# A change to a kernel

A Trainium2 kernel in raw Bass. Each change is traced through the code before it is run; then its result is given, and at the end why.

## The inputs

From the reference program:

~~~python
kernel_name = 'mk_xattn_ffn_d1_seqx_r4_c6ec25'
~~~

The reference program's inputs, by name, type and shape:

~~~text
x: float32 [16, 128, 256]
ctx_1024: float32 [16, 128, 256]
L0_xattn_wqg: float32 [256]
L0_xattn_bqg: float32 [256]
L0_xattn_wkg: float32 [256]
L0_xattn_bkg: float32 [256]
L0_xattn_wvg: float32 [256]
L0_xattn_bvg: float32 [256]
L0_xattn_wql: float32 [256]
L0_xattn_bql: float32 [256]
L0_xattn_wkl: float32 [256]
L0_xattn_bkl: float32 [256]
L0_xattn_wvl: float32 [256]
L0_xattn_bvl: float32 [256]
L0_xattn_wp: float32 [256]
L0_xattn_bp: float32 [256]
L0_ffn_gate_w: float32 [256, 8]
L0_ffn_w1: float32 [8, 256, 1024]
L0_ffn_b1: float32 [8, 1024]
L0_ffn_w2: float32 [8, 1024, 256]
L0_ffn_b2: float32 [8, 256]
~~~

## The kernel

This version passes the check below. Parts that the changes do not touch are left out, as marked.

~~~python
from contextlib import ExitStack
import concourse.bass as bass
from concourse import mybir
ALU = mybir.AluOpType
ACT = mybir.ActivationFunctionType
AX = mybir.AxisListType
F32 = mybir.dt.float32
I32 = mybir.dt.int32
BF16 = mybir.dt.bfloat16
F16 = mybir.dt.float16
P = 128
EPS = 1e-5
BIG = 3.0e38
def after(eng, sem, value):
    if not isinstance(value, int) or value > 0:
        eng.wait_ge(sem, value)
def run_steps(eng, first, last, steady, step):
    begin, end = steady
    for i in range(first, begin):
        step(i, i)
    with eng.Fori(0, (end - begin) // 2) as pair:
        for u in (begin, begin + 1):
            step(pair * 2 + u, u)
    for i in range(end, last):
        step(i, i)
def xattn_moe_kernel(nc, x, ctx_in, wqg, bqg, wkg, bkg, wvg, bvg, wql, bql, wkl, bkl, wvl, bvl, wp, bp,
                     gate_w, w1, b1, w2, b2, out):
    T, _, D = x.shape
    E, _, F = w1.shape
    C = D // P
    FC = F // P
    NH = 4
    HD = D // NH
    TOKENS = T * P
    NB = 2 * TOKENS // P + E - 1
    ROWS = TOKENS + P
    SCALE = float(D) ** -0.5
    XSCALE = 256.0
    WSCALE = 2.0 ** 14
    GROUPS = 4
    TG = T // GROUPS
    xn_dram = nc.dram_tensor("xn_rows", (ROWS, D + E), F32, kind="Internal").ap()
    acc_dram = nc.dram_tensor("acc_rows", (ROWS, D), F32, kind="Internal").ap()
    out_rows = out.rearrange("b s d -> (b s) d")
    with ExitStack() as ctx:
        def sb(name, shape, dt=F32):
            return ctx.enter_context(nc.sbuf_tensor(name, shape, dt))
        def sem(name):
            return ctx.enter_context(nc.semaphore(name))
        W1 = sb("W1", [P, E, C, 2, F], F16)
        W2 = sb("W2", [P, E, FC, D])
        W1in = W2[:, :, :, :].rearrange("p e c d -> p e (c d)")\
            .rearrange("p e (c f) -> p e c f", f=F)
# ... lines 54 to 58 left out
        X = sb("X", [P, T, D])
        XW = X[:, :, :].rearrange("p t d -> p (t d)").bitcast(F16)\
            .rearrange("p (n c r f) -> p n c r f", n=2, c=C, r=2)
        CX = sb("CX", [P, 2, NH, 2, HD])
        def carver(whole):
            used = [0]
            def piece(*shape):
                n = 1
                for s in shape:
                    n *= s
                a = whole[:, used[0]:used[0] + n]
                used[0] += n
                names = "abcd"[:len(shape)]
                return a.rearrange(f"p ({' '.join(names)}) -> p {' '.join(names)}", **dict(zip(names, shape)))
            return piece
# ... lines 74 to 77 left out
        QW = att(2, D)
        QB = att(2, D)
        KW = att(2, D)
        KB = att(2, D)
        BP = att(D)
        ident = sb("ident", [P, P])
        ones = sb("ones", [P, P], BF16)
        ones32 = sb("ones32", [P, P])
        notri = sb("notri", [P, P], BF16)
        vrows = sb("vrows", [NH * 2 + C, P])
        vcols = sb("vcols", [P, NH * 2 + C])
        b2rows = sb("b2rows", [E, D])
        b2rest = sb("b2rest", [E, D])
        b2part = sb("b2part", [E, 3, D], BF16)
        b1rows = sb("b1rows", [E * FC, P])
        b1T = sb("b1T", [P, E * FC])
        GW = sb("GW", [P, C, E])
        half = sb("half", [P, 1])
# ... lines 96 to 102 left out
        nmax = sb("nmax", [P, 2, 4])
        ex = att(2, 4, HD)
        pr = att(2, 4, HD)
        rsum = sb("rsum", [P, 2, 4])
        rinv = sb("rinv", [P, 2, 4])
        rw = sb("rw", [P, 2, 4])
        squares = att(F // 2)[:, :].bitcast(BF16)
        aT = att(C, P)
        vT = att(2, NH, P)
        xn = sb("xn", [P, 2, D])
        xnT = sb("xnT", [P, C, P])
        iotaE = sb("iotaE", [P, E])
        iotaB = sb("iotaB", [P, NB])
# ... lines 116 to 149 left out
        V = rout(2 * T * NB // 2)[:, :].bitcast(F16).rearrange("p (t b) -> p t b", b=NB)
        ohR = rout(2 * T * P // 2)[:, :].bitcast(F16).rearrange("p (t s) -> p t s", s=P)
        tv = sb("tv", [P, NB])
        row_of = sb("row_of", [P, NB], I32)
        w_of = sb("w_of", [P, 2])
        gix = sb("gix", [P, 2], I32)
        six = sb("six", [P, 2], I32)
        XG = exs(2, D + E)
        XT = exs(2 * C * P)[:, :].bitcast(F16).rearrange("p (n r c t) -> p n r c t", n=2, r=2, c=C)
        hb = exs(FC, P)
        hT = exs(2, FC, P)
        Y = exs(2, D)
        B2 = sb("B2", [3, E, D], BF16)
        ones3 = sb("ones3", [3, P], BF16)
        ps = [ctx.enter_context(nc.psum_tensor(f"bank{n}", [P, 512], F32)) for n in range(8)]
        pS = [ps[n][:, 0:4 * HD].rearrange("p (c g e) -> p c g e", c=C, g=2) for n in range(2)]
        pCT = [ps[n][:, :].rearrange("p (h n) -> p h n", h=NH) for n in (2, 7)]
        pAT = ps[3][:, 0:D].rearrange("p (c d) -> p c d", c=C)
        pO = ps[4][:, 0:D]
        pXT = ps[5][:, 0:D].rearrange("p (c n) -> p c n", c=C)
        pL = ps[6][:, 0:T * E].rearrange("p (t e) -> p t e", e=E)
        pMisc = ps[6][:, T * E:3 * T * E]
        pTok = ps[7][:, 0:NB]
        pHT = [[ps[2 * n + m][:, :].rearrange("p (c n) -> p c n", n=P) for m in range(2)] for n in range(2)]
        pY = [ps[4][:, 0:D], ps[5][:, 0:D]]
        pGT = ps[6][:, 0:D].rearrange("p (c n) -> p c n", c=C)
        x_in = [sem(f"x_in{g}") for g in range(GROUPS)]
        c_in = [sem(f"c_in{n}") for n in range(2)]
        kc_in, qc_in, bp_in, v_in, w_in = sem("kc_in"), sem("qc_in"), sem("bp_in"), sem("v_in"), sem("w_in")
        b2_in, b2_cut, b2_placed = sem("b2_in"), sem("b2_cut"), sem("b2_placed")
        w1s_in = [sem(f"w1s_in{n}") for n in range(2)]
        zero_out = sem("zero_out")
        xn_out = [sem(f"xn_out{n}") for n in range(2)]
        x1_out = sem("x1_out")
        acc_in = [sem(f"acc_in{g}") for g in range(2 * GROUPS)]
        res_out = sem("res_out")
        made = sem("made")
        zeroed = sem("zeroed")
        kscaled = sem("kscaled")
        vtr, vcopied = sem("vtr"), sem("vcopied")
        w1_in = [sem(f"w1_in{n}") for n in range(2)]
        sq_ok, sqsum_ok, wsum_ok, wpow_ok, scale_step, scale_ok = (
            sem("sq_ok"), sem("sqsum_ok"), sem("wsum_ok"), sem("wpow_ok"), sem("scale_step"), sem("scale_ok"))
        high_ok, low_ok = sem("high_ok"), sem("low_ok")
        st1a, st1, rsa, rs_ok = sem("st1a"), sem("st1"), sem("rsa"), sem("rs_ok")
        qmul, q_ok, kmul, k_ok, xb_ok = sem("qmul"), sem("q_ok"), sem("kmul"), sem("k_ok"), sem("xb_ok")
        s_ok, max_ok, exp_ok, inv_ok, rw_ok, pr_ok = (sem("s_ok"), sem("max_ok"), sem("exp_ok"), sem("inv_ok"),
                                                      sem("rw_ok"), sem("pr_ok"))
        ct_ok, vt_ok, at_ok, as_ok, o_ok = sem("ct_ok"), sem("vt_ok"), sem("at_ok"), sem("as_ok"), sem("o_ok")
        x1_ok, st2a, st2, xn_ok = sem("x1_ok"), sem("st2a"), sem("st2"), sem("xn_ok")
        xt_ok, xts_ok, l_ok = sem("xt_ok"), sem("xts_ok"), sem("l_ok")
        waited_pool, waited_dve = sem("waited_pool"), sem("waited_dve")
        route = sem("route")
        gap_ok, gate_exp = sem("gap_ok"), sem("gate_exp")
        mask_ok, rank_ok = sem("mask_ok"), sem("rank_ok")
        expert_ok = sem("expert_ok")
        w_ok, ohb_ok, ohr_ok, table_mm, tok_ok = sem("w_ok"), sem("ohb_ok"), sem("ohr_ok"), sem("table_mm"), sem("tok_ok")
        comb_mul, comb_ok, comb_out, v_ok = sem("comb_mul"), sem("comb_ok"), sem("comb_out"), sem("v_ok")
        gix_ok, six_ok = sem("gix_ok"), sem("six_ok")
        xg_ok = [sem(f"xg_ok{n}") for n in range(2)]
        got_w, xh_ok = sem("got_w"), sem("xh_ok")
# ... lines 211 to 213 left out
        MADE = 15
        RS_FIRST = -3
        A_FIRST, A_LAST = -4, T + 5
        STEADY = (4, 10)
        B_LAST = NB + 2
        B_FROM, B_TO = 3, NB - 2
        B_TO -= (B_TO - B_FROM) % 2
        B_STEADY = (B_FROM, B_TO)
        def tile_on(i):
            return not isinstance(i, int) or 0 <= i < T
        SQ, SCALES = 2, 2 + E
        CUT = SCALES + 2
        def expert_on(i, u, start):
            return start <= u < start + E
        def block_on(i):
            return not isinstance(i, int) or 0 <= i < NB
        def group_loaded(eng, sems, t):
            if isinstance(t, int):
                eng.wait_ge(sems[t // TG], 16)
            else:
                for s in sems:
                    eng.wait_ge(s, 16)
        block = ctx.enter_context(nc.Block())
        @block.sync
        def _(sp):
            def load_group(dst, src, g, s):
                sp.dma_start(dst[:, g * TG:(g + 1) * TG, :],
                             src[g * TG:(g + 1) * TG].rearrange("t p d -> p t d")).then_inc(s, 16)
            def load_ctx(t, n):
                for r in range(2):
                    sp.dma_start(CX[:, n, :, r, :], ctx_in[bass.ds(t, 1)].rearrange("a p (h e) -> p (a h) e", e=HD))\
                      .then_inc(c_in[n], 16)
            load_group(X, x, 0, x_in[0])
            load_ctx(0, 0)
            for dst, srcs in ((KW, (wkg, wkl)), (KB, (bkg, bkl))):
                for n, src in enumerate(srcs):
                    sp.dma_start(dst[:, n, :], src.partition_broadcast(P)).then_inc(kc_in, 16)
            load_ctx(1, 1)
            load_group(X, x, 1, x_in[1])
            sp.dma_start(BP[:, :], bp.partition_broadcast(P)).then_inc(bp_in, 16)
            for g in range(2, GROUPS):
                load_group(X, x, g, x_in[g])
            sp.wait_ge(zeroed, 1)
            sp.dma_start(xn_dram[TOKENS:ROWS, :], pr.rearrange("p n a d -> p (n a d)")[:, 0:D + E]).then_inc(zero_out, 16)
            sp.dma_start(acc_dram[TOKENS:ROWS, :], pr[:, 0].rearrange("p a d -> p (a d)")).then_inc(zero_out, 16)
            def tiles(i, u):
                t = i + 4
                if tile_on(t) and not (isinstance(t, int) and t < 2):
                    sp.wait_ge(k_ok, t - 1)
                    sp.wait_ge(ct_ok, t - 1)
                    load_ctx(t, u % 2)
                t = i - 1
                if tile_on(t):
                    sp.wait_ge(x1_ok, t + 1)
                    sp.dma_start(acc_dram[bass.ds(t * P, P), :], X[:, bass.ds(t, 1), :].rearrange("p a d -> p (a d)"))\
                      .then_inc(x1_out, 16)
                t, n = i - 2, u % 2
                if tile_on(t):
                    sp.wait_ge(xn_ok, t + 1)
                    sp.dma_start(xn_dram[bass.ds(t * P, P), 0:D], xn[:, n, :]).then_inc(xn_out[n], 16)
                e = i + 4
                if isinstance(e, int) and 0 <= e < E:
# ... lines 276 to 287 left out
            def stage(b, n):
                if block_on(b):
                    e = sp.value_load(expert[0:1, bass.ds(b, 1)], min_val=0, max_val=E - 1)
                    after(sp, h_ok, 2 * (b - 1))
                    if isinstance(b, int) and b == 1:
                        sp.wait_ge(xg_ok[0], 16)
                    sp.dma_start(XW[:, n], W1[:, bass.ds(e, 1)].rearrange("p a c r f -> p (a c) r f"))\
                      .then_inc(w1s_in[n], 16)
            run_steps(sp, 0, NB, B_STEADY, lambda i, u: stage(i, u % 2))
            TH = TG // 2
# ... lines 298 to 304 left out
        def _(pool):
            for dst, srcs in ((QW, (wqg, wql)), (QB, (bqg, bql))):
                for n, src in enumerate(srcs):
                    pool.dma_start(dst[:, n, :], src.partition_broadcast(P)).then_inc(qc_in, 16)
            pool.memset(pr, 0.0).then_inc(zeroed, 1)
            pool.memset(half[:, :], -0.5).then_inc(made, 1)
            pool.memset(eps[:, :], EPS).then_inc(made, 1)
            pool.memset(ident[:, :], 0.0).then_inc(made, 1)
            pool.memset(ones[:, :], 1.0).then_inc(made, 1)
            pool.memset(ones32[:, :], 1.0).then_inc(made, 1)
            pool.wait_ge(made, 5)
            pool.affine_select(out=ident[:, :], in_=ident[:, :], compare_op=ALU.not_equal, fill=1.0, base=0,
                               pattern=[[-1, P]], channel_multiplier=1).then_inc(made, 1)
            pool.memset(notri[:, :], 0.0).then_inc(zeroed, 1)
# ... lines 319 to 338 left out
            def attention(i, u):
                t, t2, r = i + 3, i - 2, (u + 1) % 2
                if tile_on(t) or tile_on(t2):
                    ln = slice(0 if tile_on(t) else 1, 2 if tile_on(t2) else 1)
                    var, inv = mv[:, r, ln, 1:2], rs[:, r, ln].rearrange("p (l o) -> p l o", o=1)
                    cols = [P, ln.stop - ln.start, 1]
                    if tile_on(t):
                        after(pool, q_ok, t - 1)
                        pool.wait_ge(st1, t + 1)
                    if tile_on(t2):
                        after(pool, xn_ok, t2 - 1)
                        pool.wait_ge(st2, t2 + 1)
                    pool.tensor_tensor(inv, var, eps[:, :].rearrange("p (l o) -> p l o", o=1).broadcast_to(cols), ALU.add)\
                        .then_inc(rsa, 1)
                    pool.wait_ge(rsa, i + (1 - RS_FIRST))
                    pool.tensor_tensor(inv, inv, half[:, :].rearrange("p (l o) -> p l o", o=1).broadcast_to(cols), ALU.pow)\
                        .then_inc(rs_ok, 1)
                t, n = i + 2, u % 2
                if tile_on(t):
                    pool.wait_ge(c_in[n], 16 * (t - n) + 32)
                    pool.wait_ge(kscaled, 2)
                    after(pool, s_ok, t - 1)
                    c = CX[:, n].rearrange("p h g e -> p g h e")
                    pool.tensor_tensor(k[:, n].rearrange("p g (h e) -> p g h e", e=HD), c,
                                       KW.rearrange("p g (h e) -> p g h e", e=HD), ALU.mult).then_inc(kmul, 1)
                    pool.wait_ge(kmul, t + 1)
                    pool.tensor_tensor(k[:, n], k[:, n], KB[:, :, :], ALU.add).then_inc(k_ok, 1)
                t = i
                if tile_on(t):
                    xt = X[:, bass.ds(t, 1), :].rearrange("p a d -> p (a d)")
                    pool.wait_ge(q_ok, t + 1)
                    pool.wait_ge(bp_in, 16)
                    pool.tensor_tensor(xt, xt, BP[:, :], ALU.add).then_inc(xb_ok, 1)
                if u == SCALES + 1:
                    pool.wait_ge(wsum_ok, 1)
                    pool.tensor_tensor(w1pow2[:, :], w1sum[:, :], half[:, :].broadcast_to([P, E]), ALU.pow).then_inc(wpow_ok, 1)
            run_steps(pool, A_FIRST, A_LAST, STEADY, attention)
            def by_expert(a):
                return a.rearrange("p (t o) -> p t o", o=1).broadcast_to([P, T, E])
# ... lines 378 to 391 left out
            def experts(i, u):
                b, n = i + 2, u % 2
                if block_on(b):
                    after(pool, xg_ok[n], 8 * (b - n))
                    pool.tensor_copy(gix[:, n:n + 1], row_of[:, bass.ds(b, 1)]).then_inc(gix_ok, 1)
                    pool.wait_ge(xn_out[1], 16 * (T // 2))
                    pool.wait_ge(gix_ok, b + 1)
                    after(pool, gt_ok, b - 1)
                    after(pool, got_w, b - 1)
                    pool.sem_inc(waited_pool, 1)
                    pool.indirect_dma_start(out=XG[:, n, :], out_offset=None, in_=xn_dram,
                                            in_offset=bass.IndirectOffsetOnAxis(ap=gix[:, n:n + 1], axis=0))\
                        .then_inc(xg_ok[n], 16)
                b, n = i - 2, u % 2
                if block_on(b):
                    after(pool, added, 16 * b)
                    pool.tensor_copy(six[:, n:n + 1], row_of[:, bass.ds(b, 1)]).then_inc(six_ok, 1)
                    pool.wait_ge(x1_out, 16 * T)
                    pool.wait_ge(six_ok, b + 1)
                    pool.wait_ge(ys_ok, b + 1)
                    pool.sem_inc(waited_pool, 1)
                    pool.indirect_dma_start(out=acc_dram,
                                            out_offset=bass.IndirectOffsetOnAxis(ap=six[:, n:n + 1], axis=0),
                                            in_=Y[:, n, :], in_offset=None, compute_op=ALU.add,
                                            bounds_check=ROWS - 1, oob_is_err=True).then_inc(added, 16)
            run_steps(pool, -2, B_LAST, B_STEADY, experts)
        @block.scalar
        def _(act):
            act.wait_ge(kc_in, 16 * 4)
            for r, (wv, bv) in enumerate(((wvg, bvg), (wvl, bvl))):
                for m, src in enumerate((wv, bv)):
                    act.dma_start(vrows[m * NH:(m + 1) * NH, r * HD:(r + 1) * HD], src.rearrange("(h e) -> h e", e=HD))\
                       .then_inc(v_in, 16)
            act.dma_start(vrows[2 * NH:2 * NH + C, :], wp.rearrange("(c p) -> c p", p=P)).then_inc(v_in, 16)
            act.dma_start(b1rows[:, :], b1.rearrange("e (c p) -> (e c) p", p=P)).then_inc(v_in, 16)
            act.dma_start(GW[:, :, :], gate_w.rearrange("(c p) e -> p c e", p=P)).then_inc(v_in, 16)
            act.dma_start(b2rows[:, :], b2).then_inc(b2_in, 16)
            act.wait_ge(vtr, 2)
            act.activation(vcols[:, :], pMisc[:, 0:2 * NH + C], ACT.Copy).then_inc(vcopied, 1)
            act.activation(b1T[:, :], pMisc[:, 64:64 + E * FC], ACT.Copy).then_inc(vcopied, 1)
            act.wait_ge(vcopied, 2)
            act.activation(vcols[:, 2 * NH:], vcols[:, 2 * NH:], ACT.Copy, scale=2.0).then_inc(vcopied, 1)
            def attention(i, u):
                t = i - 1
                if tile_on(t):
                    act.wait_ge(at_ok, t + 1)
                    after(act, o_ok, t)
                    act.activation(aT, pAT, ACT.Copy).then_inc(as_ok, 1)
                t, n = i, u % 2
                if tile_on(t):
                    act.wait_ge(max_ok, t + 1)
                    after(act, pr_ok, t - 1)
                    for a in range(4):
                        act.activation(ex[:, n, a, :], pS[n][:, a // 2, a % 2, :], ACT.Exp, bias=nmax[:, n, a:a + 1],
                                       accum_out=rsum[:, n, a:a + 1]).then_inc(exp_ok, 1)
                t = i - 3
                if tile_on(t):
                    act.wait_ge(xt_ok, t + 1)
                    after(act, l_ok, t)
                    act.activation(xnT[:, :, :], pXT, ACT.Copy).then_inc(xts_ok, 1)
                t, n = i + 1, (u + 1) % 2
                if tile_on(t):
                    act.wait_ge(ct_ok, t + 1)
                    after(act, o_ok, t - 1)
                    for h in range(NH):
                        act.activation(vT[:, n, h, :], pCT[n][:, h, :], ACT.Identity,
                                       bias=vcols[:, NH + h:NH + h + 1], scale=vcols[:, h:h + 1]).then_inc(vt_ok, 1)
                e, n = i - SQ, (u - SQ) % 2
                if expert_on(i, u, SQ):
                    act.wait_ge(w1_in[n], 8 * (e - n) + 16)
                    for c in range(C):
                        after(act, sq_ok, C * e + c)
                        act.activation(squares, W1in[:, bass.ds(e, 1), c, :].rearrange("p a f -> p (a f)"), ACT.Square,
                                       accum_out=w1sq[:, bass.ds(e, 1), c]).then_inc(sq_ok, 1)
                if expert_on(i, u, CUT):
                    e = i - CUT
                    act.wait_ge(scale_ok, 2)
                    for c in range(C):
                        act.activation(W1[:, bass.ds(e, 1), c, 0, :].rearrange("p a f -> p (a f)"),
                                       W1in[:, bass.ds(e, 1), c, :].rearrange("p a f -> p (a f)"), ACT.Copy,
                                       scale=w1scale[:, bass.ds(e, 1)]).then_inc(high_ok, 1)
            run_steps(act, A_FIRST, A_LAST, STEADY, attention)
            act.wait_ge(b2_cut, 5)
            for r in range(3):
                act.dma_start(B2[r:r + 1, :, :], b2part[:, r, :]).then_inc(b2_placed, 16)
            act.wait_ge(gap_ok, 1)
            act.activation(ew, sel, ACT.Exp).then_inc(gate_exp, 1)
            def experts(i, u):
                b, n = i + 1, (u + 1) % 2
                if block_on(b):
                    act.wait_ge(gt_ok, b + 1)
                    after(act, h_ok, 2 * (b - 1))
                    act.activation(XT[:, n, 0], pGT, ACT.Copy, scale=XSCALE).then_inc(xh_ok, 1)
                b, n = i, u % 2
                if block_on(b):
                    after(act, y_ok, b - 1)
                    for m in range(2):
                        act.wait_ge(hb_ok, 2 * b + (m + 1))
                        act.activation(hT[:, n, 4 * m:4 * m + 4, :], hb[:, 4 * m:4 * m + 4, :], ACT.Gelu)\
                           .then_inc(gelu_ok, 1)
            run_steps(act, -1, B_LAST, B_STEADY, experts)
            TH = TG // 2
# ... lines 494 to 499 left out
        def _(dve):
            def attention(i, u):
                t, n = i, u % 2
                if tile_on(t):
                    dve.wait_ge(s_ok, t + 1)
                    after(dve, exp_ok, 4 * (t - 1))
                    dve.tensor_reduce(nmax[:, n, :], pS[n].rearrange("p c g e -> p (c g) e"), AX.X, ALU.max,
                                      negate=True).then_inc(max_ok, 1)
                if u == A_FIRST + 2:
                    dve.wait_ge(kc_in, 16 * 4)
                    dve.tensor_scalar(KW[:, :, :], KW[:, :, :], SCALE, None, ALU.mult).then_inc(kscaled, 1)
                    dve.tensor_scalar(KB[:, :, :], KB[:, :, :], SCALE, None, ALU.mult).then_inc(kscaled, 1)
                tq, ts, n = i + 2, i + 4, u % 2
                if tile_on(tq):
                    xb = X[:, bass.ds(tq, 1), :].broadcast_to([P, 2, D])
                    dve.wait_ge(rs_ok, tq + 1)
                    dve.wait_ge(qc_in, 16 * 4)
                    after(dve, q_ok, tq)
                    dve.scalar_tensor_tensor(out=qu, in0=xb, scalar=mv[:, n, 0, 0:1], in1=QW,
                                             op0=ALU.subtract, op1=ALU.mult).then_inc(qmul, 1)
                if tile_on(ts):
                    group_loaded(dve, x_in, ts)
                    after(dve, st1, ts)
                    dve.sem_inc(waited_dve, 1)
                    dve.bn_stats(st6[:, 0, :], X[:, bass.ds(ts, 1), :].rearrange("p a d -> p (a d)")).then_inc(st1a, 1)
                if tile_on(tq):
                    after(dve, s_ok, tq - 1)
                    dve.wait_ge(qmul, tq + 1)
                    dve.scalar_tensor_tensor(out=q[:, n], in0=qu, scalar=rs[:, n, 0:1],
                                             in1=QB, op0=ALU.mult, op1=ALU.add).then_inc(q_ok, 1)
                if tile_on(ts):
                    dve.wait_ge(st1a, ts + 1)
                    after(dve, qmul, ts - 1)
# ... lines 533 to 535 left out
                if u == SCALES + 1:
                    dve.wait_ge(sqsum_ok, 1)
                    dve.tensor_scalar(w1sum[:, :], pMisc[:, 0:E], 1e-30, None, ALU.max).then_inc(wsum_ok, 1)
                if u == SCALES + 2:
                    dve.wait_ge(wpow_ok, 1)
# ... lines 541 to 543 left out
                    dve.tensor_scalar(undone, power, -1.0, float(0x7F000000), ALU.mult, ALU.add).then_inc(scale_step, 1)
                    dve.tensor_scalar(w1scale[:, :], w1pow2[:, :], WSCALE, None, ALU.mult).then_inc(scale_ok, 1)
                    dve.wait_ge(scale_step, 2)
                    dve.tensor_scalar(h_unscale[:, :], h_unscale[:, :], 1.0 / (WSCALE * XSCALE), None, ALU.mult)\
                       .then_inc(scale_ok, 1)
                t = i
                if tile_on(t):
                    dve.wait_ge(exp_ok, 4 * (t + 1))
                    dve.reciprocal(rinv[:, n, :], rsum[:, n, :]).then_inc(inv_ok, 1)
                tn = i - 2
                if tile_on(tn):
                    dve.wait_ge(rs_ok, tn + (3 - RS_FIRST))
                    after(dve, xn_out[n], 8 * (tn - n))
                    after(dve, xt_ok, tn - 1)
                    dve.tensor_scalar(xn[:, n, :], X[:, bass.ds(tn, 1), :].rearrange("p a d -> p (a d)"),
                                      mv[:, (u + 1) % 2, 1, 0:1], rs[:, (u + 1) % 2, 1:2], ALU.subtract, ALU.mult)\
                       .then_inc(xn_ok, 1)
                if tile_on(t):
                    dve.wait_ge(inv_ok, t + 1)
                    dve.wait_ge(vcopied, 3)
                    dve.tensor_tensor(rw[:, n, :].rearrange("p (c g) -> p c g", c=C),
                                      rinv[:, n, :].rearrange("p (c g) -> p c g", c=C),
                                      vcols[:, 2 * NH:].rearrange("p (c o) -> p c o", o=1).broadcast_to([P, C, 2]),
                                      ALU.mult).then_inc(rw_ok, 1)
                    dve.wait_ge(rw_ok, t + 1)
                    after(dve, at_ok, t - 1)
                    dve.wait_ge(zero_out, 32)
                    dve.tensor_tensor(pr[:, n], ex[:, n],
                                      rw[:, n, :].rearrange("p (a b) -> p a b", b=1).broadcast_to([P, 4, HD]),
                                      ALU.mult).then_inc(pr_ok, 1)
                t, n = i - 1, u % 2
                if tile_on(t):
                    xt = X[:, bass.ds(t, 1), :].rearrange("p a d -> p (a d)")
                    dve.wait_ge(xb_ok, t + 1)
                    dve.wait_ge(o_ok, t + 1)
                    dve.tensor_tensor(xt, pO, xt, ALU.add).then_inc(x1_ok, 1)
                    dve.wait_ge(x1_ok, t + 1)
                    after(dve, st2, t)
                    dve.sem_inc(waited_dve, 1)
# ... lines 583 to 597 left out
            run_steps(dve, A_FIRST, A_LAST, STEADY, attention)
            dve.wait_ge(b2_in, 16)
            cuts = [0]
            def cut(ins):
                ins.then_inc(b2_cut, 1)
                cuts[0] += 1
                dve.wait_ge(b2_cut, cuts[0])
            cut(dve.tensor_copy(b2part[:, 0, :], b2rows[:, :]))
            cut(dve.tensor_tensor(b2rest[:, :], b2rows[:, :], b2part[:, 0, :], ALU.subtract))
            cut(dve.tensor_copy(b2part[:, 1, :], b2rest[:, :]))
            cut(dve.tensor_tensor(b2rest[:, :], b2rest[:, :], b2part[:, 1, :], ALU.subtract))
            cut(dve.tensor_copy(b2part[:, 2, :], b2rest[:, :]))
            steps = [0]
            def chain(ins):
                ins.then_inc(route, 1)
                steps[0] += 1
                dve.wait_ge(route, steps[0])
            def over_e(a):
                return a.rearrange("p (t o) -> p t o", o=1).broadcast_to([P, T, E])
            iota_te = iotaE[:, :].rearrange("p (o e) -> p o e", o=1).broadcast_to([P, T, E])
            dve.wait_ge(zeroed, 4)
            dve.wait_ge(l_ok, T)
            dve.wait_ge(made, MADE)
            logits = pL
# ... lines 622 to 639 left out
            dve.wait_ge(rank_ok, 1)
            pBack = pMisc[:, 0:T * E].rearrange("p (e t) -> p e t", t=T)
            chain(dve.tensor_tensor_scan(tmpC.rearrange("p e t -> p (e t)"), segm[:, :, :].rearrange("p e t -> p (e t)"),
                                         pMisc[:, T * E:2 * T * E], 0.0, ALU.mult, ALU.add))
            last = tmpC[:, :, T - 1:T].rearrange("p e o -> p (e o)")
            chain(dve.tensor_scalar(cnt_i[:, :], last, float(P - 1), None, ALU.add))
# ... lines 646 to 663 left out
                              ALU.is_equal).then_inc(ohb_ok, 1)
            slots = slot_i[:, :, :].rearrange("p n (t o) -> p (n t) o", o=1)
            for h in range(N2 // 4):
                dve.tensor_tensor(ohR[:, 4 * h:4 * h + 4, :],
                                  iotaR[:, :].rearrange("p (o s) -> p o s", o=1).broadcast_to([P, 4, P]),
                                  slots[:, 4 * h:4 * h + 4].broadcast_to([P, 4, P]), ALU.is_equal).then_inc(ohr_ok, 1)
                if h == 1:
                    chain(dve.tensor_tensor(cmpb, iotaB128[:, :].rearrange("p (b o) -> p b o", o=1)
                                            .broadcast_to([P, NB, E]),
                                            cslot[:, :].rearrange("p (o e) -> p o e", o=1).broadcast_to([P, NB, E]),
                                            ALU.is_ge))
                    chain(dve.tensor_reduce(ebf[:, :], cmpb, AX.X, ALU.add))
                    dve.tensor_scalar(expert[:, :], ebf[:, :], float(E - 1), None, ALU.min).then_inc(expert_ok, 1)
            dve.wait_ge(table_mm, N2)
            chain(dve.tensor_scalar(tv[:, :], pTok, 0.0, slotno[:, 0:1], ALU.is_ge, ALU.mult))
            dve.scalar_tensor_tensor(out=row_of[:, :], in0=pTok, scalar=float(TOKENS), in1=tv[:, :],
                                     op0=ALU.add, op1=ALU.add).then_inc(tok_ok, 1)
            dve.wait_ge(tok_ok, 1)
            dve.wait_ge(expert_ok, 1)
            def experts(i, u):
                b, n = i + 1, (u + 1) % 2
                if block_on(b):
                    dve.wait_ge(xh_ok, b + 1)
                    after(dve, h_ok, 2 * (b - 1))
                    dve.scalar_tensor_tensor(out=XT[:, n, 1], in0=pGT, scalar=XSCALE, in1=XT[:, n, 0],
                                             op0=ALU.mult, op1=ALU.subtract).then_inc(gts_ok, 1)
                b, n = i, u % 2
                if block_on(b):
                    e = dve.value_load(expert[0:1, bass.ds(b, 1)], min_val=0, max_val=E - 1)
                    after(dve, ys_ok, b - 1)
                    dve.wait_ge(xg_ok[n], 8 * (b + 2 - n))
                    dve.tensor_copy(w_of[:, n:n + 1], XG[:, n, bass.ds(e + D, 1)]).then_inc(got_w, 1)
                    for m in range(2):
                        dve.wait_ge(h_ok, 2 * b + (m + 1))
                        after(dve, gelu_ok, 2 * b + (m - 1) if not isinstance(b, int) else 2 * b + m - 1)
                        dve.scalar_tensor_tensor(out=hb[:, 4 * m:4 * m + 4, :], in0=pHT[n][m],
                                                 scalar=h_unscale[:, bass.ds(e, 1)],
                                                 in1=b1T[:, bass.ds(e * FC + 4 * m, 4)]
                                                 .rearrange("p (c o) -> p c o", o=1).broadcast_to([P, 4, P]),
                                                 op0=ALU.mult, op1=ALU.add).then_inc(hb_ok, 1)
                b, n = i - 1, (u - 1) % 2
                if block_on(b):
                    dve.wait_ge(y_ok, b + 1)
                    after(dve, added, 16 * (b - 1))
                    dve.wait_ge(got_w, b + 1)
                    dve.tensor_scalar(Y[:, n, :], pY[n], w_of[:, n:n + 1], None, ALU.mult).then_inc(ys_ok, 1)
            run_steps(dve, -1, B_LAST, B_STEADY, experts)
        @block.tensor
        def _(pe):
            pe.wait_ge(made, MADE)
            pe.wait_ge(v_in, 16 * 7)
            pe.transpose(pMisc[:, 0:2 * NH + C], vrows[:, :], ident[0:2 * NH + C, 0:2 * NH + C]).then_inc(vtr, 1)
            pe.transpose(pMisc[:, 64:64 + E * FC], b1rows[:, :], ident[0:E * FC, 0:E * FC]).then_inc(vtr, 1)
            def attention(i, u):
                t, n = i + 1, (u + 1) % 2
                if tile_on(t):
                    pe.wait_ge(q_ok, t + 1)
                    pe.wait_ge(k_ok, t + 1)
                    after(pe, exp_ok, 4 * (t - 1))
                    for c in range(C):
                        for g in range(2):
                            for h in range(2):
                                ch = slice(c * P + h * HD, c * P + (h + 1) * HD)
                                mm = pe.matmul(pS[n][h * HD:(h + 1) * HD, c, g, :], q[:, n, g, ch], k[:, n, g, ch],
                                               start=True, stop=True)
                    mm.then_inc(s_ok, 1)
                t, n = i + 2, u % 2
                if tile_on(t):
                    pe.wait_ge(c_in[n], 16 * (t - n) + 32)
                    after(pe, vt_ok, 4 * (t - 1))
                    for h in range(NH):
                        mm = pe.transpose(pCT[n][:, h, :],
                                          CX[:, n, h].rearrange("p g e -> p (g e)"), ident[:, :])
                    mm.then_inc(ct_ok, 1)
                t, n = i - 3, (u - 3) % 2
                if tile_on(t):
                    pe.wait_ge(xn_ok, t + 1)
                    after(pe, xts_ok, t)
                    for c in range(C):
                        mm = pe.transpose(pXT[:, c, :], xn[:, n, c * P:(c + 1) * P], ident[:, :])
                    mm.then_inc(xt_ok, 1)
                t, n = i - 1, (u - 1) % 2
                if tile_on(t):
                    pe.wait_ge(as_ok, t + 1)
                    pe.wait_ge(vt_ok, 4 * (t + 1))
                    after(pe, x1_ok, t)
                    for h in range(NH):
                        mm = pe.matmul(pO[:, h * HD:(h + 1) * HD], vT[:, n, h, :],
                                       aT[:, h // 2, (h % 2) * HD:(h % 2 + 1) * HD], start=True, stop=True)
                    mm.then_inc(o_ok, 1)
                if u == SCALES + 1:
                    pe.wait_ge(wsum_ok, 1)
                t = i - 4
                if tile_on(t):
                    pe.wait_ge(xts_ok, t + 1)
                    for c in range(C):
                        mm = pe.matmul(pL[:, bass.ds(t, 1), :].rearrange("p a e -> p (a e)"), xnT[:, c, :], GW[:, c, :],
                                       start=(c == 0), stop=(c == C - 1))
                    mm.then_inc(l_ok, 1)
                t, n = i, u % 2
                if tile_on(t):
                    pe.wait_ge(pr_ok, t + 1)
                    after(pe, as_ok, t)
                    for c in range(C):
                        mm = pe.transpose(pAT[:, c, :], pr[:, n, 2 * c:2 * c + 2, :].rearrange("p g e -> p (g e)"),
                                          ident[:, :])
                    mm.then_inc(at_ok, 1)
                if u == SCALES:
                    pe.wait_ge(sq_ok, C * E)
                    for c in range(C):
                        mm = pe.matmul(pMisc[:, 0:E], ones32[:, :], w1sq[:, :, c], start=(c == 0), stop=(c == C - 1))
                    mm.then_inc(sqsum_ok, 1)
            run_steps(pe, A_FIRST, A_LAST, STEADY, attention)
            pe.wait_ge(mask_ok, 1)
            pe.matmul(pMisc[:, 0:T * E], notri[:, :], chosen[:, :], start=True, stop=True)
            pe.matmul(pMisc[:, T * E:2 * T * E], ones[:, :], chosen[:, :], start=True, stop=True).then_inc(rank_ok, 1)
            for t in range(2 * T):
                pe.wait_ge(ohr_ok, t // 4 + 1)
                pe.wait_ge(v_ok, t // T + 1)
                pe.matmul(pTok, ohR[:, t, :], V[:, t, :], start=(t == 0), stop=(t == 2 * T - 1)).then_inc(table_mm, 1)
            pe.wait_ge(w_in, 16 * E)
            pe.wait_ge(b2_placed, 16 * 3)
            pe.wait_ge(expert_ok, 1)
            def experts(i, u):
                b, n = i + 1, (u + 1) % 2
                if block_on(b):
                    pe.wait_ge(xg_ok[n], 8 * (b + 2 - n))
                    after(pe, gts_ok, b)
                    for c in range(C):
                        mm = pe.transpose(pGT[:, c, :], XG[:, n, c * P:(c + 1) * P], ident[:, :])
                    mm.then_inc(gt_ok, 1)
                b, n = i, u % 2
                if block_on(b):
                    pe.wait_ge(w1s_in[n], 8 * (b + 2 - n))
                    pe.wait_ge(gts_ok, b + 1)
                    after(pe, hb_ok, 2 * (b - 1))
                    for m in range(2):
                        for f in range(4 * m, 4 * m + 4):
                            for c in range(C):
                                for w, x in ((0, 0), (0, 1), (1, 0)):
                                    mm = pe.matmul(pHT[n][m][:, f % 4, :], XW[:, n, c, w, f * P:(f + 1) * P],
                                                   XT[:, n, x, c, :], start=(c == 0 and w == 0 and x == 0),
                                                   stop=(c == C - 1 and w == 1))
                        mm.then_inc(h_ok, 1)
                b, n = i - 1, (u - 1) % 2
                if block_on(b):
                    e = pe.value_load(expert[0:1, bass.ds(b, 1)], min_val=0, max_val=E - 1)
                    pe.wait_ge(gelu_ok, 2 * (b + 1))
                    after(pe, ys_ok, b - 1)
                    for f in range(FC):
                        pe.matmul(pY[n], hT[:, n, f, :], W2[:, bass.ds(e, 1), f, :].rearrange("p a d -> p (a d)"),
                                  start=(f == 0), stop=False)
                    pe.matmul(pY[n], ones3[:, :], B2[:, bass.ds(e, 1), :].rearrange("p a d -> p (a d)"),
                              start=False, stop=True).then_inc(y_ok, 1)
            run_steps(pe, -1, B_LAST, B_STEADY, experts)
_INS = ["x", "ctx_1024", "L0_xattn_wqg", "L0_xattn_bqg", "L0_xattn_wkg", "L0_xattn_bkg", "L0_xattn_wvg", "L0_xattn_bvg",
        "L0_xattn_wql", "L0_xattn_bql", "L0_xattn_wkl", "L0_xattn_bkl", "L0_xattn_wvl", "L0_xattn_bvl", "L0_xattn_wp",
        "L0_xattn_bp", "L0_ffn_gate_w", "L0_ffn_w1", "L0_ffn_b1", "L0_ffn_w2", "L0_ffn_b2"]
def kernel(**inputs):
# ... lines 823 to 828 left out
    for name in _INS:
        a = _np.ascontiguousarray(inputs[name])
        arrays[f"in_{name}"] = a
        args.append(nc.dram_tensor(f"in_{name}", a.shape, _mybir.dt.from_np(a.dtype), kind="ExternalInput").ap())
    args.append(nc.dram_tensor("out_0", inputs["x"].shape, _mybir.dt.float32, kind="ExternalOutput").ap())
# ... lines 834 to 837 left out
~~~

## The check

Each version is built for the chip and then run in the instruction-level simulator with its race detector on. The run must end, and the outputs must be finite and agree with the reference within bounds. A version can fail by a data race, a semaphore race, a deadlock, NaN or inf, wrong values, a read of memory that it has not written, or a refusal by the build. The simulator fills memory that was never written with NaN and refuses most reads of bytes that still belong to an earlier tile. The race detector takes semaphore waits and drains, with what follows from them, as order. Queue order serves between TensorE's matmuls and transposes, except in the row-tile case below; on another engine it does not order a compute instruction's write after an earlier compute instruction's read, whatever the distance. It also counts as data races, when nothing orders them, two engines on one PSUM bank and 32-partition quadrant, reads included; two matmuls from different row tiles of one tiling mode into one bank and quadrant; and two Pool instructions in which different Q7 cores both read or both write the same 16 partitions, the cores being counted from each operand's start partition. A wait on an engine's compute instruction covers its earlier compute instructions. Most reads of SBUF or PSUM bytes last written under another tensor's name are refused, padding included.

## Change 1, to the kernel above

~~~diff
--- before.py
+++ after.py
@@ -188,6 +188,7 @@
         kscaled = sem("kscaled")
         vtr, vcopied = sem("vtr"), sem("vcopied")
         w1_in = [sem(f"w1_in{n}") for n in range(2)]
+        b1_in, gw_in, b1_tr, b1_ok = sem("b1_in"), sem("gw_in"), sem("b1_tr"), sem("b1_ok")
         sq_ok, sqsum_ok, wsum_ok, wpow_ok, scale_step, scale_ok = (
             sem("sq_ok"), sem("sqsum_ok"), sem("wsum_ok"), sem("wpow_ok"), sem("scale_step"), sem("scale_ok"))
         high_ok, low_ok = sem("high_ok"), sem("low_ok")
@@ -244,15 +245,23 @@
                     sp.dma_start(CX[:, n, :, r, :], ctx_in[bass.ds(t, 1)].rearrange("a p (h e) -> p (a h) e", e=HD))\
                       .then_inc(c_in[n], 16)
             load_group(X, x, 0, x_in[0])
-            load_ctx(0, 0)
             for dst, srcs in ((KW, (wkg, wkl)), (KB, (bkg, bkl))):
                 for n, src in enumerate(srcs):
                     sp.dma_start(dst[:, n, :], src.partition_broadcast(P)).then_inc(kc_in, 16)
+            load_ctx(0, 0)
+            for r, (wv, bv) in enumerate(((wvg, bvg), (wvl, bvl))):
+                for m, src in enumerate((wv, bv)):
+                    sp.dma_start(vrows[m * NH:(m + 1) * NH, r * HD:(r + 1) * HD], src.rearrange("(h e) -> h e", e=HD))\
+                      .then_inc(v_in, 16)
+            sp.dma_start(vrows[2 * NH:2 * NH + C, :], wp.rearrange("(c p) -> c p", p=P)).then_inc(v_in, 16)
             load_ctx(1, 1)
+            sp.dma_start(BP[:, :], bp.partition_broadcast(P)).then_inc(bp_in, 16)
             load_group(X, x, 1, x_in[1])
-            sp.dma_start(BP[:, :], bp.partition_broadcast(P)).then_inc(bp_in, 16)
+            sp.dma_start(b1rows[:, :], b1.rearrange("e (c p) -> (e c) p", p=P)).then_inc(b1_in, 16)
+            sp.dma_start(GW[:, :, :], gate_w.rearrange("(c p) e -> p c e", p=P)).then_inc(gw_in, 16)
             for g in range(2, GROUPS):
                 load_group(X, x, g, x_in[g])
+            sp.dma_start(b2rows[:, :], b2).then_inc(b2_in, 16)
             sp.wait_ge(zeroed, 1)
             sp.dma_start(xn_dram[TOKENS:ROWS, :], pr.rearrange("p n a d -> p (n a d)")[:, 0:D + E]).then_inc(zero_out, 16)
             sp.dma_start(acc_dram[TOKENS:ROWS, :], pr[:, 0].rearrange("p a d -> p (a d)")).then_inc(zero_out, 16)
@@ -417,19 +426,9 @@
             run_steps(pool, -2, B_LAST, B_STEADY, experts)
         @block.scalar
         def _(act):
-            act.wait_ge(kc_in, 16 * 4)
-            for r, (wv, bv) in enumerate(((wvg, bvg), (wvl, bvl))):
-                for m, src in enumerate((wv, bv)):
-                    act.dma_start(vrows[m * NH:(m + 1) * NH, r * HD:(r + 1) * HD], src.rearrange("(h e) -> h e", e=HD))\
-                       .then_inc(v_in, 16)
-            act.dma_start(vrows[2 * NH:2 * NH + C, :], wp.rearrange("(c p) -> c p", p=P)).then_inc(v_in, 16)
-            act.dma_start(b1rows[:, :], b1.rearrange("e (c p) -> (e c) p", p=P)).then_inc(v_in, 16)
-            act.dma_start(GW[:, :, :], gate_w.rearrange("(c p) e -> p c e", p=P)).then_inc(v_in, 16)
-            act.dma_start(b2rows[:, :], b2).then_inc(b2_in, 16)
-            act.wait_ge(vtr, 2)
+            act.wait_ge(vtr, 1)
             act.activation(vcols[:, :], pMisc[:, 0:2 * NH + C], ACT.Copy).then_inc(vcopied, 1)
-            act.activation(b1T[:, :], pMisc[:, 64:64 + E * FC], ACT.Copy).then_inc(vcopied, 1)
-            act.wait_ge(vcopied, 2)
+            act.wait_ge(vcopied, 1)
             act.activation(vcols[:, 2 * NH:], vcols[:, 2 * NH:], ACT.Copy, scale=2.0).then_inc(vcopied, 1)
             def attention(i, u):
                 t = i - 1
@@ -444,18 +443,6 @@
                     for a in range(4):
                         act.activation(ex[:, n, a, :], pS[n][:, a // 2, a % 2, :], ACT.Exp, bias=nmax[:, n, a:a + 1],
                                        accum_out=rsum[:, n, a:a + 1]).then_inc(exp_ok, 1)
-                t = i - 3
-                if tile_on(t):
-                    act.wait_ge(xt_ok, t + 1)
-                    after(act, l_ok, t)
-                    act.activation(xnT[:, :, :], pXT, ACT.Copy).then_inc(xts_ok, 1)
-                t, n = i + 1, (u + 1) % 2
-                if tile_on(t):
-                    act.wait_ge(ct_ok, t + 1)
-                    after(act, o_ok, t - 1)
-                    for h in range(NH):
-                        act.activation(vT[:, n, h, :], pCT[n][:, h, :], ACT.Identity,
-                                       bias=vcols[:, NH + h:NH + h + 1], scale=vcols[:, h:h + 1]).then_inc(vt_ok, 1)
                 e, n = i - SQ, (u - SQ) % 2
                 if expert_on(i, u, SQ):
                     act.wait_ge(w1_in[n], 8 * (e - n) + 16)
@@ -470,7 +457,21 @@
                         act.activation(W1[:, bass.ds(e, 1), c, 0, :].rearrange("p a f -> p (a f)"),
                                        W1in[:, bass.ds(e, 1), c, :].rearrange("p a f -> p (a f)"), ACT.Copy,
                                        scale=w1scale[:, bass.ds(e, 1)]).then_inc(high_ok, 1)
+                t = i - 3
+                if tile_on(t):
+                    act.wait_ge(xt_ok, t + 1)
+                    after(act, l_ok, t)
+                    act.activation(xnT[:, :, :], pXT, ACT.Copy).then_inc(xts_ok, 1)
+                t, n = i + 1, (u + 1) % 2
+                if tile_on(t):
+                    act.wait_ge(ct_ok, t + 1)
+                    after(act, o_ok, t - 1)
+                    for h in range(NH):
+                        act.activation(vT[:, n, h, :], pCT[n][:, h, :], ACT.Identity,
+                                       bias=vcols[:, NH + h:NH + h + 1], scale=vcols[:, h:h + 1]).then_inc(vt_ok, 1)
             run_steps(act, A_FIRST, A_LAST, STEADY, attention)
+            act.wait_ge(b1_tr, 1)
+            act.activation(b1T[:, :], pMisc[:, 0:E * FC], ACT.Copy).then_inc(b1_ok, 1)
             act.wait_ge(b2_cut, 5)
             for r in range(3):
                 act.dma_start(B2[r:r + 1, :, :], b2part[:, r, :]).then_inc(b2_placed, 16)
@@ -560,7 +561,7 @@
                        .then_inc(xn_ok, 1)
                 if tile_on(t):
                     dve.wait_ge(inv_ok, t + 1)
-                    dve.wait_ge(vcopied, 3)
+                    dve.wait_ge(vcopied, 2)
                     dve.tensor_tensor(rw[:, n, :].rearrange("p (c g) -> p c g", c=C),
                                       rinv[:, n, :].rearrange("p (c g) -> p c g", c=C),
                                       vcols[:, 2 * NH:].rearrange("p (c o) -> p c o", o=1).broadcast_to([P, C, 2]),
@@ -711,9 +712,8 @@
         @block.tensor
         def _(pe):
             pe.wait_ge(made, MADE)
-            pe.wait_ge(v_in, 16 * 7)
+            pe.wait_ge(v_in, 16 * 5)
             pe.transpose(pMisc[:, 0:2 * NH + C], vrows[:, :], ident[0:2 * NH + C, 0:2 * NH + C]).then_inc(vtr, 1)
-            pe.transpose(pMisc[:, 64:64 + E * FC], b1rows[:, :], ident[0:E * FC, 0:E * FC]).then_inc(vtr, 1)
             def attention(i, u):
                 t, n = i + 1, (u + 1) % 2
                 if tile_on(t):
@@ -754,6 +754,8 @@
                 if u == SCALES + 1:
                     pe.wait_ge(wsum_ok, 1)
                 t = i - 4
+                if u == 4:
+                    pe.wait_ge(gw_in, 16)
                 if tile_on(t):
                     pe.wait_ge(xts_ok, t + 1)
                     for c in range(C):
@@ -774,6 +776,9 @@
                         mm = pe.matmul(pMisc[:, 0:E], ones32[:, :], w1sq[:, :, c], start=(c == 0), stop=(c == C - 1))
                     mm.then_inc(sqsum_ok, 1)
             run_steps(pe, A_FIRST, A_LAST, STEADY, attention)
+            pe.wait_ge(b1_in, 16)
+            pe.transpose(pMisc[:, 0:E * FC], b1rows[:, :], ident[0:E * FC, 0:E * FC]).then_inc(b1_tr, 1)
+            pe.wait_ge(b1_ok, 1)
             pe.wait_ge(mask_ok, 1)
             pe.matmul(pMisc[:, 0:T * E], notri[:, :], chosen[:, :], start=True, stop=True)
             pe.matmul(pMisc[:, T * E:2 * T * E], ones[:, :], chosen[:, :], start=True, stop=True).then_inc(rank_ok, 1)
~~~

### Trace

1. The diff, in order.
- New semaphores `b1_in, gw_in, b1_tr, b1_ok`.
- sync: `load_ctx(0, 0)` goes after the K loads. The `vrows` loads (`v_in`), `BP`, `b1rows` (`b1_in`), `GW` (`gw_in`) and `b2rows` (`b2_in`) are issued here in a new order.
- scalar: its DMAs and `wait_ge(kc_in, 64)` go; `vtr` is 1; the `b1T` copy goes; the wait for `vcopied` is 1.
- scalar loop: the `xnT` and `vT` blocks move behind the `squares` and `W1` blocks.
- scalar, after the loop: wait `b1_tr`, copy `pMisc[:, 0:E * FC]` to `b1T`, `b1_ok`.
- vector: `vcopied` 3 becomes 2.
- tensor: `v_in` 16*7 becomes 16*5; the early b1 transpose goes; `gw_in` is awaited at `u == 4`; after the loop come a b1 transpose into `pMisc[:, 0:E * FC]`, `b1_tr`, and a wait for `b1_ok`.

2. Counts. `v_in` now gets 2*2 loads plus `wp`, five in all, 80, and PE waits for 80. `b1_in` and `gw_in` have one DMA each and a wait for 16. Each wait is for the full total, so no partial fill by another DMA can satisfy it. `vcopied` gets the `vcols` copy (1) and the in-place doubling (2). The doubling waits for 1, and DVE waits for 2. These agree.

3. Is `GW` read before it lands? The first reader is `t = i - 4 = 0`, at i = 4, which is u = 4 in the first trip of `Fori` (steady 4..10). The wait stands just before the matmul. Later trips (i = 6, 8) repeat a wait already met, and u = 5 and u >= 10 follow it on the same in-order PE queue. Closed.

4. `b1T` on the vector side: it is read in `experts`, behind `rank_ok`. PE reaches the `rank_ok` matmul only after `wait_ge(b1_ok, 1)`, and ACT raises that on the copy that writes `b1T`. Closed through `b1_ok` to `rank_ok`.

5. Does the ACT reorder deadlock? The steady range and SQ = 2 give u = 2, 3, then three pairs at u = 4, 5; `L0_ffn_w1` is [8, 256, 1024], so E = 8, SCALES = 10 and CUT = 12. At u = 12 ACT now waits for `scale_ok` 2 before `xnT` of tile 9 and `vT` of tile 13. DVE raises it at u = 12, behind `wpow_ok` from Pool at u = 11. Pool waits there for `wsum_ok`, from DVE at u = 11, behind `sqsum_ok` from PE at u = 10. PE at i = 10 needs `xts_ok` 7 (ACT i = 9) and `vt_ok` 40 (`vT` of tile 9, ACT i = 8). DVE at i = 12 needs `s_ok` 13, from the first block of PE at i = 11, which needs `exp_ok` 44 (ACT i = 10). None needs `vT` 13 or `xnT` 9. For the square at ACT i = 2, `w1_in` of expert 0 comes from sync steps with `e = i + 4`, so i = -4, far ahead, though part of those lines is left out. No cycle appears in the printed lines.

6. Bank 6 early in the run: ACT reads `pMisc` for `vcols` after `vtr` 1. The next PE write to bank 6 is `pL` tile 0, which waits for `xts_ok` 1, raised by ACT later than the copy. The `pMisc[:, 0:E]` sum waits for `sq_ok` 16, also later on ACT. DVE's read of it is fenced from later PE writes by `wait_ge(wsum_ok, 1)` at u = 11. Closed.

7. Bank 6 after the loop. `pL = ps[6][:, 0:T * E]` and `pMisc = ps[6][:, T * E:3 * T * E]` have disjoint columns in one bank, on all four quadrants. The last `pL` matmul is tile T-1 at i = T+3, and it brings `l_ok` to T. PE ends its loop at i = T+4, then runs `pe.wait_ge(b1_in, 16)` and the new transpose into `pMisc`. `b1_in` depends only on a DMA issued near the start.

8. What does DVE do in that window? It waits for `zeroed` 4, `l_ok` T and `made`, then sets `logits = pL` and starts the routing chain. The chain must read the logits to produce the mask, and `mask_ok` is what PE waits for after the new lines. The chain's exact lines are left out. DVE waits on neither `b1_tr` nor `b1_ok` in the diff, and these names are new, so no left-out line waits on them.

9. Could something else order the pair? PE's `mask_ok` wait used to put every PE write after the logits reads; the transpose now stands before it. The `b2_cut` chain runs from DVE to ACT, the wrong direction. `gate_exp` comes from ACT after its `b1T` copy, so DVE work behind `gate_exp` is ordered. But ACT first waits for `gap_ok`, which DVE can raise only after selecting values from the logits, so those first reads precede it. The DVE logits read and the PE transpose both follow `l_ok` T with nothing between them.

10. The ACT copy of `pMisc` to `b1T` waits only for `b1_tr`. It and the DVE logits read are two engines on bank 6 in the same quadrants. The Trainium skill's PSUM page counts reads against reads, even at disjoint columns, as a collision, and the check does so too. This second pair is also open.

11. Weighing: counts, `GW`, `b1T` ordering and the moved ACT blocks hold. The late b1 transpose in bank 6 and its ACT copy are unordered with DVE's reads of `pL`. The b1 transpose needs only a long-finished DMA after the PE loop, so it falls close to the start of routing. The missing order exists on every schedule and precedes any output. The forecast is a data race by PSUM bank conflict on bank 6.

Verdict before the run: it fails with a data race (chance of passing: 6 in 100).

### Result

The version failed with a data race.

~~~text
PsumBankConflict: PSUM bank conflict (core 0): DVE READ(bank6) and the earlier Activation READ(bank6) both use PSUM bank 6, partitions 0-31, and nothing orders them: the earlier instruction is Activation instruction #195 and engine DVE is only synchronized with Activation instructions through #194.
Prior Instruction I-1218 : ACT Activation wait:S[b1_tr]>=1 out=[dt.float32@b1T_set:[[64, 128], [1, 64]]] in=[dt.float32@bank6_set+128:[[512, 128], [1, 64]], 0, 1, 0] func=ActivationFunctionType.Copy  update:S[b1_ok]++1
Current Instruction I-1980 : DVE TensorReduce wait:S[made]>=15 out=[dt.float32@m12_set:[[32, 128], [1, 16]]] in=[dt.float32@bank6_set:[[512, 128], [8, 16], [1, 8]]] op=AluOpType.max axis=AxisListType.X  update:S[route]++1
~~~

## Trying a fix

Step 10 found this pair: Activation I-1218 is the late `b1T` copy, behind `b1_tr`, and DVE I-1980 reads bank 6 columns from 0, `pL`. Step 9 has the transpose's half. A DVE wait for `b1_ok` orders both before the logits.

~~~diff
--- before.py
+++ after.py
@@ -619,4 +619,5 @@
             dve.wait_ge(zeroed, 4)
             dve.wait_ge(l_ok, T)
+            dve.wait_ge(b1_ok, 1)
             dve.wait_ge(made, MADE)
             logits = pL
~~~

`b1_ok` follows the copy, which follows `b1_tr` and so the transpose; all routing reads of bank 6 then come later. No cycle shows: PE needs only `b1_in` after its loop, and ACT waits for `b1_tr` before `b2_cut`. `b1_ok` has one increment and both waits ask for 1. The risk left is a second conflict, hidden by this one, in the moved loads or ACT blocks or in left-out lines; it looks small. Chance of passing: 90 in 100.

The patched version passed the check.

The run confirms that `dve.wait_ge(b1_ok, 1)` clears the reported conflict and that no second fault or deadlock shows; the patched version was not run on a chip. This cures the fault, and the late b1 load and transpose stay. It gives up the overlap of DVE's routing start with the b1 transpose and copy. Placing both b1 accesses in another bank free by then would keep that overlap, but would need its own fences.

## Why change 1 failed

The deciding rule is in the stated check and the Trainium skill's PSUM page: two engines' accesses to one bank and quadrant conflict when nothing orders them, reads and disjoint columns included.

In the passing kernel the b1 transpose and copy ran before attention, and `dve.wait_ge(vcopied, 3)` put both before the logits reads.

On a chip, overlapping accesses raise `PSUM_COLLISION` and can return wrong data; whether they would overlap here is not run.

The trace in hindsight. The forecast was right. Step 10 decided it, and the message reports exactly its pair. Steps 8 and 9 rested on left-out routing lines; I-1980, reading `bank6_set` from column 0 and updating `route`, confirms that the chain reads the logits there. The pair of PE transpose and DVE read in steps 7 to 9 is likely also unordered, but the message does not name it; in the patched version the wait for `b1_ok` orders both pairs. Step 5's finding of no cycle in the reordered ACT blocks is supported by the pass, because that order remains there.

To carry over. When a PSUM transpose and its evacuation are moved later, list every engine's accesses to that whole bank in the new window, reads at disjoint columns included. Check that each cross-engine pair that shares a quadrant is ordered, directly or through other waits, not just the producer and its copy.
